# A change to a kernel

A Trainium2 kernel in raw Bass. Each change is traced through the code before it is run; then its result is given, and at the end why.

## The inputs

From the reference program:

~~~python
kernel_name = 'mk_flamingo_gated_d1_seqx_r2_970b48'
~~~

The reference program's inputs, by name, type and shape:

~~~text
x: float32 [2, 2048, 512]
ctx_1024: float32 [2, 77, 512]
mask_BxSxS2_ik0: int32 [2, 2048, 77]
g_xattn: float32 [1]
g_ffn: float32 [1]
L0_xattn_Wq: float32 [512, 512]
L0_xattn_bq: float32 [512]
L0_xattn_Wk: float32 [512, 512]
L0_xattn_bk: float32 [512]
L0_xattn_Wv: float32 [512, 512]
L0_xattn_bv: float32 [512]
L0_xattn_Wo: float32 [512, 512]
L0_xattn_bo: float32 [512]
L0_ffn_gate_w: float32 [8, 512]
L0_ffn_w1: float32 [8, 512, 2048]
L0_ffn_w2: float32 [8, 2048, 512]
~~~

## The kernel

This version passes the check below. Parts that the changes do not touch are left out, as marked.

~~~python
from contextlib import ExitStack
import numpy as np
import concourse.bass as bass
from concourse import mybir
F32 = mybir.dt.float32
F32R = mybir.dt.float32r
BF16 = mybir.dt.bfloat16
I32 = mybir.dt.int32
U32 = mybir.dt.uint32
ALU = mybir.AluOpType
ACT = mybir.ActivationFunctionType
AX = mybir.AxisListType
P = 128
BANK = 512
EPS = 1e-5
MASKED = -1.0e30
BITS = 30
BITS_PER_STEP = 3
CANDS = 2 ** BITS_PER_STEP - 1
STEPS = BITS // BITS_PER_STEP
def wait(eng, sem, value):
    if not isinstance(value, int) or value > 0:
        eng.wait_ge(sem, value)
class Tally:
    def __init__(self, sem):
        self.sem, self.n = sem, 0
    def mark(self, ins):
        ins.then_inc(self.sem, 1)
        self.n += 1
        return self.n
def flamingo_layer(nc, x, ctx_in, mask, g_xattn, g_ffn, Wq, bq, Wk, bk, Wv, bv, Wo, bo, gate_w, w1, w2, out):
    B, S, D = x.shape
    J = ctx_in.shape[1]
    E, _, F = w1.shape
    CAP = 2 * S // E
    KD = D // P
    KF = F // P
    TB = S // P
    NT = B * TB
    Q = 4
    NQ = NT // Q
    QB = NQ // B
    NC = CAP // P
    G = B * E
    BJ = B * J
    JE = J + E
    NV = 5
    SCALE = float(D) ** -0.5
# ... lines 49 to 52 left out
    xn_rows = [nc.dram_tensor(f"xn_rows{b}", [S, D], F32, kind="Internal").ap() for b in range(B)]
# ... lines 54 to 58 left out
    with whole:
        def sem(name):
            return whole.enter_context(nc.semaphore(name))
        def keep(name, shape, dt):
            return whole.enter_context(nc.sbuf_tensor(name, shape, dt))
        bank = [whole.enter_context(nc.psum_tensor(f"bank{i}", [P, BANK], F32)) for i in range(8)]
# ... lines 65 to 73 left out
        def choice(name, dt, shape=(P, TB, E)):
            return chooser.enter_context(nc.sbuf_tensor(name, list(shape), dt))
# ... lines 76 to 108 left out
        def first(name, shape, dt, stack=early):
            return stack.enter_context(nc.sbuf_tensor(name, shape, dt))
        with early:
# ... lines 112 to 160 left out
            x_s = first("x_s", [P, 3, Q, D], F32)
        weights = keep("weights", [P, KF, 4, D], F32R)
        W1_HIGH, W1_LOW, W2_HIGH, W2_LOW = range(4)
        hf = keep("hf", [P, 2, CAP], F32)
        hh = keep("hh", [P, 2, CAP], F32R)
        hl = keep("hl", [P, 2, CAP], F32R)
        raw1 = keep("raw1", [P, 2, KD, P], F32)
        raw2 = keep("raw2", [P, 2, D], F32)
        consts = sem("consts")
        pool_start = sem("pool_start")
# ... lines 171 to 174 left out
        gates_done = sem("gates_done")
        vo_sum = sem("vo_sum")
        x_in = [sem(f"x_in{i}") for i in range(3)]
        mask_in = sem("mask_in")
        x_summed = sem("x_summed")
        mean_ready = sem("mean_ready")
        squares_done = sem("squares_done")
        x1_stats = sem("x1_stats")
        pool_own = sem("pool_own")
        dve_own = sem("dve_own")
        normed1 = sem("normed1")
        deviated2 = sem("deviated2")
        normed2 = sem("normed2")
        turned = sem("turned")
        turn_out = sem("turn_out")
        scored = sem("scored")
        mask_ready = sem("mask_ready")
        sc_ready = sem("sc_ready")
        smax_ready = sem("smax_ready")
        exped = sem("exped")
        weighed = sem("weighed")
        routed = sem("routed")
        added = sem("added")
        logit_out = sem("logit_out")
        x1_out = [sem(f"x1_out{i}") for i in range(2)]
        xn_out = [sem(f"xn_out{i}") for i in range(2)]
        pdiff = sem("pdiff")
        pexped = sem("pexped")
        bit_count = sem("bit_count")
        bit_total = sem("bit_total")
        pick_in = sem("pick_in")
        pick_sum = sem("pick_sum")
        iotas = sem("iotas")
        w1_in = [sem(f"w1_in{i}") for i in range(2)]
        w2_in = [sem(f"w2_in{i}") for i in range(2)]
        w1_high = sem("w1_high")
        w2_high = sem("w2_high")
        w1_low = sem("w1_low")
        w2_low = sem("w2_low")
        hot = sem("hot")
        slots_sum = sem("slots_sum")
        slots_own = sem("slots_own")
        row_ready = sem("row_ready")
        slots_ready = sem("slots_ready")
        gathered = [sem(f"gathered{i}") for i in range(NC)]
        gathers = sem("gathers")
        scatters = sem("scatters")
        x_turned = sem("x_turned")
        x_high = sem("x_high")
        x_split = sem("x_split")
        h_sum = sem("h_sum")
        h_act = sem("h_act")
        h_high = sem("h_high")
        h_split = sem("h_split")
        y_sum = sem("y_sum")
        y_chunk = sem("y_chunk")
        y_act = sem("y_act")
        y_dve = sem("y_dve")
        scattered = [sem(f"scattered{i}") for i in range(NC)]
        block = whole.enter_context(nc.Block())
        steps = []
        def add(name, i, by, after=None):
            steps.append((name, i, by, None if after is None else step_at[after]))
            step_at[name, i] = len(steps) - 1
        step_at = {}
        by_turns = ["act", "dve"]
        add("cols", 0, "act")
        for b in range(B):
            add("ctx", b, by_turns[(b + 1) % 2])
        for k in range(KD):
            add("turn_k", k, by_turns[(k + 1) % 2])
        for h in range(2):
            add("kT", h, by_turns[(h + 1) % 2], ("turn_k", KD - 1))
        add("turn_v", 0, "dve")
        for h in range(2):
            add("qk", h, by_turns[h], ("kT", 1))
        add("cb", 0, "act", ("kT", 1))
        add("turn_v", 1, "dve")
        add("turn_v", 2, "act")
# ... lines 254 to 266 left out
        PREP_BANKS = (bank[0], bank[1], bank[5], bank[7])
        BC = 3 * KD
        needs_in = {"cols": (0, 5 * 16), "ctx": (1, 16), "turn_k": (2, 16), "qk": (3, 16), "turn_v": (4, 16),
                    "turn_o": (5, 16)}
        def wait_evacuated(eng, n):
            for by, done in (("act", prep_act), ("dve", prep_dve)):
                wait(eng, done, sum(step[2] == by for step in steps[:n + 1]))
        def prep_pe(pe):
            pe.wait_ge(consts, 1)
            for n, (name, i, _, after) in enumerate(steps):
# ... lines 277 to 280 left out
                if n >= 4:
                    wait_evacuated(pe, n - 4)
                if after is not None:
                    wait_evacuated(pe, after)
                if name == "cols":
# ... lines 286 to 297 left out
                elif name in ("kT", "vT"):
                    wt = wkT if name == "kT" else wvT
                    for h in range(2):
                        for k in range(KD):
# ... lines 302 to 334 left out
        def prep_out(eng, mine, is_act):
            def copy(dst, src, scale=None, bias=None):
                if is_act:
                    if bias is not None:
                        return eng.activation(dst, src, ACT.Identity, bias=bias)
                    return eng.activation(dst, src, ACT.Copy, scale=1.0 if scale is None else scale)
                if bias is not None:
                    return eng.tensor_scalar(dst, src, bias, None, ALU.add)
                if scale is not None:
                    return eng.tensor_scalar(dst, src, scale, None, ALU.mult)
                return eng.tensor_copy(dst, src)
            for n, (name, i, by, _) in enumerate(steps):
# ... lines 347 to 360 left out
                elif name in ("kT", "vT"):
                    eng.wait_ge(prep_act, 1)
                    for h in range(2):
                        c = 2 * i + h
                        at = c + (0 if name == "kT" else KD)
                        last = copy((kT if name == "kT" else vT)[:, c, :], bk[:, h * BJ:(h + 1) * BJ],
                                    bias=cols[:, at:at + 1])
                elif name == "cb":
# ... lines 369 to 394 left out
        for it in range(NQ + 1):
            turns += [("x", it, i) for i in range(Q) if it < NQ]
            turns += [("e", it - 1, 0)] if it >= 1 else []
            turns += [("s", it, 0)] if it < NQ else []
        turn_at = {t: n for n, t in enumerate(turns)}
        T_BANKS = (2, 3, 4)
        O_BANKS = (bank[0], bank[1])
        VG_BANK, SC_BANK, CHOICE_BANK = bank[5], bank[6], bank[7]
        CHOOSE_FROM, PLACES = QB + 1, 3
        def turn_bank(turn):
            return bank[T_BANKS[turn_at[turn] % 3]]
        def pe_bank_free(pe, turn):
            wait(pe, turn_out, turn_at[turn] - 2)
        def attention_pe(pe, between):
            for it in range(NQ + 1):
# ... lines 410 to 428 left out
                if q < NQ:
# ... lines 430 to 439 left out
                    last.then_inc(turned, 1)
                else:
                    between(it - 1, 2)
                for i in range(Q):
                    q = it - 1
                    if q >= 0:
                        b = q // QB
                        if i == 0:
                            if q == 0:
                                wait_evacuated(pe, len(steps) - 1)
                            pe.wait_ge(turn_out, turn_at["e", q, 0] + 1)
                            wait(pe, logit_out, q)
                        n = Q * q + i
                        wait(pe, added, n - 1)
                        pe.matmul(O_BANKS[n % 2][:, :], eT[:, q % 2, i * P:(i + 1) * P], vo[:, b, :],
                                  start=True, stop=True).then_inc(weighed, 1)
# ... lines 456 to 460 left out
                    if i == 1 and q < NQ:
                        pe.wait_ge(turn_out, turn_at["s", q, 0] + 1)
                        wait(pe, sc_ready, q)
                        for t in range(Q):
                            last = pe.transpose(SC_BANK[:, t * JE:(t + 1) * JE], sT[:, q % 2, t * P:(t + 1) * P],
# ... lines 466 to 470 left out
        def attention_act(act):
            def sums(q):
                act.wait_ge(x_in[q % 3], 16 * (q // 3 + 1))
                wait(act, squares_done, q)
                for i in range(Q):
                    last = act.activation(spare[:, i, :], x_s[:, q % 3, i, :], ACT.Copy,
                                          accum_out=xsum[:, q % 2, i:i + 1])
                last.then_inc(x_summed, 1)
                act.wait_ge(x_summed, q + 1)
                act.activation(xmean[:, q % 2, :], xsum[:, q % 2, :], ACT.Copy, scale=-1.0 / D).then_inc(mean_ready, 1)
            def squares(q):
                act.wait_ge(mean_ready, q + 1)
                wait(act, normed1, q - 1)
                for i in range(Q):
                    last = act.activation(spare[:, i, :], x_s[:, q % 3, i, :], ACT.Square,
                                          bias=xmean[:, q % 2, i:i + 1], accum_out=xvar[:, q % 2, i:i + 1])
                last.then_inc(squares_done, 1)
            sums(0)
            for it in range(NQ + 1):
# ... lines 490 to 499 left out
                if q >= 0:
                    act.wait_ge(turned, turn_at["e", q, 0] + 1)
                    wait(act, routed, q - 1)
                    act.wait_ge(consts, 3)
                    act.activation(eT[0:J, q % 2, :], turn_bank(("e", q, 0))[0:J, :], ACT.Copy).then_inc(turn_out, 1)
# ... lines 505 to 510 left out
                if q < NQ:
                    squares(q)
                    act.wait_ge(turned, turn_at["s", q, 0] + 1)
                    wait(act, scored, q - 1)
                    act.activation(sT[:, q % 2, :], turn_bank(("s", q, 0))[0:JE, :], ACT.Copy).then_inc(turn_out, 1)
                    if q + 1 < NQ:
# ... lines 517 to 523 left out
                                              bias=smaxn[:, q % 2, i:i + 1], accum_out=rsum[:, q % 2, i:i + 1])
                    last.then_inc(exped, 1)
        def attention_pool(pool):
            own = Tally(pool_own)
            def first_deviations(q):
                s = q % 2
                pool.wait_ge(squares_done, q + 1)
                own.mark(pool.tensor_scalar(norm1[:, s, 0, :], xvar[:, s, :], 1.0 / D, EPS, ALU.mult, ALU.add))
                pool.wait_ge(pool_own, own.n)
                pool.tensor_tensor(norm1[:, s, 1, :], norm1[:, s, 0, :], powers[:, :], ALU.pow).then_inc(normed1, 1)
            def second_deviations(q):
                mv, nm, s = mv2, norm2, q % 2
                own.mark(pool.tensor_scalar(nm[:, s, 0, :], mv[:, s, :, 1], EPS, None, ALU.add))
                own.mark(pool.tensor_scalar(nm[:, s, 1, :], mv[:, s, :, 0], -1.0, None, ALU.mult))
                pool.wait_ge(pool_own, own.n)
                pool.tensor_tensor(nm[:, s, 2, :], nm[:, s, 0, :], powers[:, :], ALU.pow).then_inc(deviated2, 1)
                pool.wait_ge(deviated2, q + 1)
                own.mark(pool.tensor_tensor(nm[:, s, 3, :], nm[:, s, 1, :], nm[:, s, 2, :], ALU.mult))
                pool.wait_ge(pool_own, own.n)
            def mask_biases(q):
                if q == 0:
                    pool.wait_ge(mask_in, 16)
                    wait_evacuated(pool, step_at["cb", 0])
                wait(pool, sc_ready, q - 1)
                wait(pool, mask_ready, q)
                own.mark(pool.tensor_scalar(mflag[:, :, :], mask_i[:, Q * q:Q * q + Q, :], 0.0, MASKED,
                                            ALU.is_equal, ALU.mult))
                pool.wait_ge(pool_own, own.n)
                pool.tensor_tensor(mbias[:, q % 2, :, :], mflag[:, :, :],
                                   cb[:, q // QB, :].unsqueeze(1).to_broadcast([P, Q, J]), ALU.add)\
                    .then_inc(mask_ready, 1)
            mask_biases(0)
            first_deviations(0)
            for it in range(NQ + 1):
                if it + 1 < NQ:
                    mask_biases(it + 1)
                if it == NQ:
                    for f in range(2):
                        weight_low_pool(pool, 0, f)
                    for c in range(NC):
                        gather_pool(pool, 0, 0, c)
                if it == 0:
                    first_deviations(1)
                q = it - 1
                if q >= 0:
                    pool.wait_ge(x1_stats, q + 1)
                    if q >= 2:
                        pool.wait_ge(logit_out, q - 1)
                        pool.wait_ge(xn_out[q % 2], 16 * (q // 2))
                    second_deviations(q)
                    for i in range(Q):
                        if i == Q // 2 and it + 1 < NQ:
                            first_deviations(it + 1)
                        pool.tensor_scalar(xn2[:, q % 2, i, :], x1[:, q % 2, i, :], norm2[:, q % 2, 2, i:i + 1],
                                           norm2[:, q % 2, 3, i:i + 1], ALU.mult, ALU.add).then_inc(normed2, 1)
        def attention_dve(dve, own, between):
            def step(ins):
                own.mark(ins)
                dve.wait_ge(dve_own, own.n)
            def logits_out(q):
                s = q % 2
                dve.wait_ge(routed, q + 1)
                step(dve.tensor_tensor(lg1[:, 0, :, :], VG_BANK[:, 0:Q * E].rearrange("p (i e) -> p i e", i=Q),
                                       rinv[:, s, :].unsqueeze(2).to_broadcast([P, Q, E]), ALU.mult))
                step(dve.tensor_tensor(lg1[:, 1, :, :], lg1[:, 0, :, :], xg1[:, s, :, :], ALU.add))
                dve.wait_ge(deviated2, q + 1)
                dve.tensor_tensor(logits[:, q // QB, (q % QB) * Q:(q % QB) * Q + Q, :], lg1[:, 1, :, :],
                                  norm2[:, s, 2, :].unsqueeze(2).to_broadcast([P, Q, E]), ALU.mult)\
                   .then_inc(logit_out, 1)
            def weigh(q, i):
                n = Q * q + i
                if i == 0:
                    dve.wait_ge(exped, q + 1)
                    step(dve.reciprocal(rinv[:, q % 2, :], rsum[:, q % 2, :]))
                    if q >= 2:
                        dve.wait_ge(x1_out[q % 2], 16 * (q // 2))
                        dve.wait_ge(normed2, Q * (q - 1))
                dve.wait_ge(weighed, n + 1)
                dve.scalar_tensor_tensor(out=x1[:, q % 2, i, :], in0=O_BANKS[n % 2][:, :],
                                         scalar=rinv[:, q % 2, i:i + 1], in1=x_s[:, q % 3, i, :],
                                         op0=ALU.mult, op1=ALU.add).then_inc(added, 1)
            for it in range(NQ + 1):
# ... lines 606 to 612 left out
                if q < NQ:
# ... lines 614 to 619 left out
                    for i in range(Q):
                        last = dve.scalar_tensor_tensor(out=sc[:, q % 2, i, :], in0=bk[:, i, 0:J],
                                                        scalar=norm1[:, q % 2, 1, i:i + 1],
                                                        in1=mbias[:, q % 2, i, :], op0=ALU.mult, op1=ALU.add)
                        own.mark(last) if i < Q - 1 else last.then_inc(sc_ready, 1)
                    dve.wait_ge(sc_ready, q + 1)
                    own.mark(dve.tensor_copy(xg1[:, q % 2, :, :], bk[:, :, J:JE]))
# ... lines 627 to 638 left out
                if 0 <= q < NQ:
# ... lines 640 to 645 left out
                    for i in range(Q):
                        last = dve.bn_aggr(mv2[:, q % 2, i, :], st2[:, i, :])
                        own.mark(last) if i < Q - 1 else last.then_inc(x1_stats, 1)
                between(it, 2)
            for c in (0, 1):
                split_tokens_dve(dve, 0, 0, c)
            logits_out(NQ - 1)
        def attention_over(eng):
            eng.wait_ge(logit_out, NQ)
            for i in range(2):
                eng.wait_ge(x1_out[i], 16 * (NQ // 2))
                eng.wait_ge(xn_out[i], 16 * (NQ // 2))
        NE = TB * E
        N_PIECES = STEPS + 2
        def flat(t):
            return t[:, :, :].rearrange("p t e -> p (t e)")
        def over_tiles(t):
            return t.unsqueeze(1).to_broadcast([P, TB, E])
        def tile_counts(dve, dst, flags):
            with nc.allow_low_precision(reason="counts up to 16"):
                return dve.tensor_reduce(dst, flags, AX.X, ALU.add)
        def choice_act(act, b):
            act.wait_ge(pdiff, b + 1)
            act.activation(flat(pexp), flat(prob), ACT.Exp).then_inc(pexped, 1)
        def choice_start_dve(dve, own, b):
            dve.wait_ge(logit_out, QB * (b + 1))
            lg = logits[:, b, :, :]
            own.mark(dve.tensor_reduce(pstat[:, 0, :], lg, AX.X, ALU.max))
            dve.wait_ge(dve_own, own.n)
            dve.tensor_tensor(prob[:, :, :], lg, pstat[:, 0, :].unsqueeze(2).to_broadcast([P, TB, E]),
                              ALU.subtract).then_inc(pdiff, 1)
        def choice_dve(dve, own, b, piece):
            def step(ins):
                own.mark(ins)
                dve.wait_ge(dve_own, own.n)
# ... lines 681 to 699 left out
            if piece < STEPS:
# ... lines 701 to 709 left out
                if b == 0:
                    reach.then_inc(bit_count, 1)
                else:
                    step(reach)
                if b == 1:
# ... lines 715 to 744 left out
        def running_place(pe, flags, at):
            d, f = CHOICE_BANK[:, at:at + NE], flat(flags)
            for s in range(1, TB):
                pe.matmul(d[:, s * E:], ones_m[:, :], f[:, 0:(TB - s) * E], start=(s == 1), stop=False,
                          skip_group_check=True)
            return pe.matmul(d, below_m[:, :], f, start=False, stop=True, skip_group_check=True)
        def choice_pe(pe, b, piece):
            if piece < STEPS:
# ... lines 753 to 756 left out
                if b == 0:
                    for t in range(TB):
                        last = pe.matmul(total.rearrange("p (c e) -> p c e", c=CANDS), ones_m[:, :],
                                         atleast[:, :, t, :],
                                         start=(t == 0), stop=(t == TB - 1))
                else:
                    last = pe.matmul(total, ones_m[:, :], count[:, :, :].rearrange("p c e -> p (c e)"),
                                     start=True, stop=True)
# ... lines 765 to 769 left out
                running_place(pe, tied, 0)
                pe.wait_ge(pick_in, 3 * b + 3)
                pe.matmul(CHOICE_BANK[:, 2 * NE:2 * NE + E], ones_m[:, :], count[:, 0, :], start=True, stop=True)\
                  .then_inc(pick_sum, 1)
        def beside_attention(do):
            def between(it, place):
                at = (it - CHOOSE_FROM) * PLACES + place
                if it == NQ and place > 0:
                    pieces = range(at, N_PIECES) if place == 1 else ()
                else:
                    pieces = range(at, at + 1) if 0 <= at < N_PIECES else ()
                for piece in pieces:
                    do(0, piece)
            return between
        H_BANKS = (bank[4], bank[5])
        Y_BANKS = (bank[0], bank[1], bank[2], bank[3])
        X_BANKS, SLOT_BANK = (bank[6], bank[7]), bank[7]
        LAG = 2
        AHEAD = 3
        def hidden_pe(pe, e, b, f, inside=None):
            n = e * 2 * KF + b * KF + f
            if f == 0:
                pe.wait_ge(x_split, (e * 2 + b + 1) * NC)
            if b == 0:
                pe.wait_ge(w1_low, e * KF + f + 1)
            wait(pe, h_act, n - 1)
            for k in range(KD):
                for part, xpart in ((W1_HIGH, xTh), (W1_HIGH, xTl), (W1_LOW, xTh)):
                    last = pe.matmul(H_BANKS[f % 2][:, :], weights[:, f, part, k * P:(k + 1) * P],
                                     xpart[:, b, k, :],
                                     start=(k == 0 and part == W1_HIGH and xpart is xTh),
                                     stop=(k == KD - 1 and part == W1_LOW))
                if k == 1 and inside is not None:
                    choice_pe(pe, 1, inside)
            last.then_inc(h_sum, 1)
        def output_pe(pe, e, b, f, inside=None):
            n = e * 2 * KF + b * KF + f
            pe.wait_ge(h_split, n + 1)
            if b == 0:
                pe.wait_ge(w2_low, e * KF + f + 1)
            if f == 0:
                wait(pe, y_act, (e * 2 + b) * 2)
                wait(pe, y_dve, (e * 2 + b) * 2)
            for c in range(NC):
                for hpart, part in ((hh, W2_HIGH), (hh, W2_LOW), (hl, W2_HIGH)):
                    last = pe.matmul(Y_BANKS[c][:, :], hpart[:, f % 2, c * P:(c + 1) * P], weights[:, f, part, :],
                                     start=(f == 0 and hpart is hh and part == W2_HIGH),
                                     stop=(f == KF - 1 and hpart is hl))
                if c == 0 and inside is not None:
                    choice_pe(pe, 1, inside)
                if f == KF - 1 and c < NC - 1:
                    last.then_inc(y_chunk, 1)
            last.then_inc(y_sum, 1)
        def slots_pe(pe, g):
            pe.wait_ge(hot, g + 1)
            for t in range(TB):
                last = pe.matmul(SLOT_BANK[:, 0:NC * NV], onehot[:, t, :],
                                 carried[:, t, :, :].rearrange("p c v -> p (c v)"),
                                 start=(t == 0), stop=(t == TB - 1))
            last.then_inc(slots_sum, 1)
        def tokens_pe(pe, g, c):
            pe.wait_ge(gathered[c], (g + 1) * 16)
            wait(pe, x_split, g * NC + c - 1)
            for k in range(KD):
                last = pe.transpose(X_BANKS[c % 2][:, k * P:(k + 1) * P], xg[:, c, k * P:(k + 1) * P], ident[:, :])
            last.then_inc(x_turned, 1)
        def hot_dve(dve, g, e, b):
            wait(dve, slots_sum, g)
            lo = slot_lo[:, b, :, bass.ds(e, 1)] if not isinstance(e, int) else slot_lo[:, b, :, e:e + 1]
            hi = slot_hi[:, b, :, bass.ds(e, 1)] if not isinstance(e, int) else slot_hi[:, b, :, e:e + 1]
            va = values[:, b, :, bass.ds(e, 1), :] if not isinstance(e, int) else values[:, b, :, e:e + 1, :]
            dve.tensor_tensor(onehot[:, :, :], iota_slot[:, :].unsqueeze(1).to_broadcast([P, TB, P]),
                              lo.to_broadcast([P, TB, P]), ALU.is_equal)
            dve.tensor_tensor(blockhot[:, :, :], iota_block[:, :].unsqueeze(1).to_broadcast([P, TB, NC]),
                              hi.to_broadcast([P, TB, NC]), ALU.is_equal).then_inc(slots_own, 1)
            dve.wait_ge(slots_own, g * 4 + 1)
            dve.tensor_tensor(carried[:, :, :, :], blockhot[:, :, :].unsqueeze(3).to_broadcast([P, TB, NC, NV]),
                              va.to_broadcast([P, TB, NC, NV]), ALU.mult).then_inc(hot, 1)
        def slots_dve(dve, g, e, b):
# ... lines 849 to 856 left out
            for c in range(NC):
                wait(dve, scattered[c], (g - 1) * 16)
            row = dve.scalar_tensor_tensor(out=slot_row[:, b, :], in0=got[:, :, 0], scalar=float(P),
                                           in1=got[:, :, 1], op0=ALU.mult, op1=ALU.add)
            if b == 0:
                row.then_inc(slots_ready, 1)
            else:
                row.then_inc(row_ready, 1)
                dve.wait_ge(row_ready, e + 1)
                dve.tensor_scalar(slot_source[:, :], slot_row[:, b, :], float(-b * S), None, ALU.add)\
                   .then_inc(slots_ready, 1)
        def first_tokens_act(act, c):
            act.wait_ge(x_turned, c + 1)
            act.activation(xTh[:, 0, :, c * P:(c + 1) * P],
                           X_BANKS[c % 2][:, :].rearrange("p (k t) -> p k t", k=KD), ACT.Copy).then_inc(x_high, 1)
        def split_tokens_dve(dve, g, b, c):
            src = X_BANKS[c % 2][:, :].rearrange("p (k t) -> p k t", k=KD)
            high, low = xTh[:, b, :, c * P:(c + 1) * P], xTl[:, b, :, c * P:(c + 1) * P]
            if not (isinstance(g, int) and g == 0):
                dve.wait_ge(x_turned, g * NC + c + 1)
                dve.tensor_copy(high, src).then_inc(x_high, 1)
            dve.wait_ge(x_high, g * NC + c + 1)
            dve.tensor_tensor(low, src, high.bitcast(F32), ALU.subtract).then_inc(x_split, 1)
        def split_hidden_dve(dve, e, b, f):
            n = e * 2 * KF + b * KF + f
            dve.wait_ge(h_act, n + 1)
            wait(dve, y_sum, n - 1)
            dve.tensor_copy(hh[:, f % 2, :], hf[:, f % 2, :]).then_inc(h_high, 1)
            dve.wait_ge(h_high, n + 1)
            dve.tensor_tensor(hl[:, f % 2, :], hf[:, f % 2, :], hh[:, f % 2, :].bitcast(F32), ALU.subtract)\
               .then_inc(h_split, 1)
        def gelu_act(act, e, b, f):
            n = e * 2 * KF + b * KF + f
            act.wait_ge(h_sum, n + 1)
            wait(act, h_split, n - 1)
            act.activation(hf[:, f % 2, :], H_BANKS[f % 2][:, :], ACT.Gelu).then_inc(h_act, 1)
        def output_rows(eng, e, b, c, done):
            g = e * 2 + b
            if c < NC - 1:
                eng.wait_ge(y_chunk, g * (NC - 1) + c + 1)
            else:
                eng.wait_ge(y_sum, e * 2 * KF + (b + 1) * KF)
            wait(eng, scattered[c], g * 16)
            gate = slot_gate[:, b, 1, c:c + 1]
            if eng is nc.scalar:
                ins = eng.activation(y[:, c, :], Y_BANKS[c][:, :], ACT.Copy, scale=gate)
            else:
                ins = eng.tensor_scalar(y[:, c, :], Y_BANKS[c][:, :], gate, None, ALU.mult)
            ins.then_inc(done, 1)
        def weight_high_act(act, e, f):
            n = e * KF + f
            used = (e - 1) * 2 * KF + KF + f + 1
            wait(act, h_sum, used)
            wait(act, y_sum, used)
            act.wait_ge(w1_in[f % 2], e * (KF // 2) * 16 + (f // 2 + 1) * 16)
            act.activation(weights[:, f, W1_HIGH, :], raw1[:, f % 2, :, :].rearrange("p k f -> p (k f)"),
                           ACT.Copy).then_inc(w1_high, 1)
            act.wait_ge(w2_in[f % 2], e * (KF // 2) * 16 + (f // 2 + 1) * 16)
            act.activation(weights[:, f, W2_HIGH, :], raw2[:, f % 2, :], ACT.Copy).then_inc(w2_high, 1)
        def weight_low_pool(pool, e, f):
            n = e * KF + f
            pool.wait_ge(w1_high, n + 1)
            pool.tensor_tensor(weights[:, f, W1_LOW, :], raw1[:, f % 2, :, :].rearrange("p k f -> p (k f)"),
                               weights[:, f, W1_HIGH, :].bitcast(F32), ALU.subtract)\
                .then_inc(w1_low, 1)
            pool.wait_ge(w2_high, n + 1)
            pool.tensor_tensor(weights[:, f, W2_LOW, :], raw2[:, f % 2, :], weights[:, f, W2_HIGH, :].bitcast(F32),
                               ALU.subtract)\
                .then_inc(w2_low, 1)
        def gather_pool(pool, g, b, c):
            pool.wait_ge(slots_ready, g + 1)
            wait(pool, x_turned, (g - 1) * NC + c + 1)
            if isinstance(g, int) and g == 0:
                for i in range(2):
                    pool.wait_ge(xn_out[i], 16 * (QB // 2))
            pool.sem_inc(gathers, 1)
            source = slot_row[:, 0, c:c + 1] if b == 0 else slot_source[:, c:c + 1]
            pool.indirect_dma_start(xg[:, c, :], None, xn_rows[b],
                                    bass.IndirectOffsetOnAxis(ap=source, axis=0))\
                .then_inc(gathered[c], 16)
        def scatter_pool(pool, e, b, c):
            g = e * 2 + b
            done, at = (y_act, c) if c < 2 else (y_dve, c - 2)
            pool.wait_ge(done, g * 2 + at + 1)
            for other in range(NC):
                wait(pool, scattered[other], g * 16)
            pool.sem_inc(scatters, 1)
            pool.indirect_dma_start(out_rows, bass.IndirectOffsetOnAxis(ap=slot_row[:, b, c:c + 1], axis=0),
                                    y[:, c, :], None, compute_op=ALU.add).then_inc(scattered[c], 16)
        USUAL = (1, 3, (4, 6, 8, 10), (6, 8, 10, 12))
        FIRST = (11, 12, (12, 12, 12, 12), (14, 14, 15, 15))
        def next_group(e, b):
            return (e, 1) if b == 0 else (e + 1, 0)
        def very_first(e, b):
            return isinstance(e, int) and e == 0 and b == 0
        def choice_piece(e, b, f):
            return f if very_first(e, b) and 1 <= f < N_PIECES else None
        def plan(e, b):
            return FIRST if very_first(e, b) else USUAL
        def new_weights(e, b, f, final):
            if isinstance(e, int) and e == 0 and b == 0:
                return [(0, f + AHEAD)] if f + AHEAD < KF else []
            if b == 0 and f < LAG and not (isinstance(e, int) and e == 0):
                return [(e, KF - LAG + f)]
            if b == 1 and f >= LAG and not final:
                return [(e + 1, f - LAG)]
            return []
        def expert_pe(pe, e, final):
            for b in range(B):
                end = final and b == B - 1
                ne, nb = next_group(e, b)
                g = e * 2 + b + 1
                hot_at, slots_at, gather_at, turn_at_f = plan(e, b)
                for f in range(KF):
                    if f + 1 < KF:
                        hidden_pe(pe, e, b, f + 1, 0 if very_first(e, b) and f == 0 else None)
                    if not end and f == slots_at:
                        slots_pe(pe, g)
                    for c in range(NC):
                        if not end and turn_at_f[c] == f:
                            tokens_pe(pe, g, c)
                    if f + 1 == KF and not end and not very_first(e, b):
                        hidden_pe(pe, ne, nb, 0)
                    output_pe(pe, e, b, f, choice_piece(e, b, f))
                    if f + 1 == KF and very_first(e, b):
                        hidden_pe(pe, ne, nb, 0)
        def expert_dve(dve, own, e, final):
            for b in range(B):
                end = final and b == B - 1
                ne, nb = next_group(e, b)
                g = e * 2 + b + 1
                hot_at, slots_at, gather_at, turn_at_f = plan(e, b)
                for f in range(KF):
                    if choice_piece(e, b, f) is not None:
                        choice_dve(dve, own, 1, choice_piece(e, b, f))
                    if f + 1 < KF:
                        split_hidden_dve(dve, e, b, f + 1)
                    if not end:
                        if f == hot_at:
                            hot_dve(dve, g, ne, nb)
                        if f == slots_at:
                            slots_dve(dve, g, ne, nb)
                        for c in range(NC):
                            if turn_at_f[c] == f:
                                split_tokens_dve(dve, g, nb, c)
                    if f + 1 == KF and not end:
                        split_hidden_dve(dve, ne, nb, 0)
                for c in (2, 3):
                    output_rows(dve, e, b, c, y_dve)
        def expert_act(act, e, final):
            for b in range(B):
                end = final and b == B - 1
                ne, nb = next_group(e, b)
                for f in range(KF):
                    if f + 1 < KF:
                        gelu_act(act, e, b, f + 1)
                    elif not end:
                        gelu_act(act, ne, nb, 0)
                    for chunk in new_weights(e, b, f, final):
                        weight_high_act(act, *chunk)
                for c in (0, 1):
                    output_rows(act, e, b, c, y_act)
        def expert_pool(pool, e, final):
            for b in range(B):
                end = final and b == B - 1
                ne, nb = next_group(e, b)
                g = e * 2 + b + 1
                hot_at, slots_at, gather_at, turn_at_f = plan(e, b)
                for f in range(KF):
                    for chunk in new_weights(e, b, f, final):
                        weight_low_pool(pool, *chunk)
                    for c in range(NC):
                        if not end and gather_at[c] == f:
                            gather_pool(pool, g, nb, c)
                for c in range(NC):
                    scatter_pool(pool, e, b, c)
        def load_weights(sp, e, f):
            n = e * KF + f
            wait(sp, w1_low, n - 1)
            sp.dma_start(raw1[:, f % 2, :, :], w1_v[e, :, :, f * P:(f + 1) * P] if isinstance(e, int) else
                         w1_v[bass.ds(e, 1), :, :, f * P:(f + 1) * P].rearrange("o p k f -> (o p) k f"))\
              .then_inc(w1_in[f % 2], 16)
            wait(sp, w2_low, n - 1)
            sp.dma_start(raw2[:, f % 2, :], w2_v[e, :, f, :] if isinstance(e, int) else
                         w2_v[bass.ds(e, 1), :, f, :].rearrange("o p d -> (o p) d"))\
              .then_inc(w2_in[f % 2], 16)
        CONSTS = 5 + CANDS
        @block.sync
        def _(sp):
            small = [(bias_rows[0:KD, :], bk.rearrange("(c p) -> c p", p=P)),
                     (bias_rows[KD:2 * KD, :], bv.rearrange("(c p) -> c p", p=P)),
                     (bias_rows[2 * KD:3 * KD, :], bq.rearrange("(c p) -> c p", p=P)),
                     (bo_all[:, :], bo.rearrange("(a d) -> a d", a=1).to_broadcast([J, D])),
                     (gate_raw[:, :], gate_w)]
            sp.dma_start(raw_k[:, :, :], Wk.rearrange("(c p) e -> p c e", p=P)).then_inc(lin[2], 16)
            for dst, src in small:
                sp.dma_start(dst, src).then_inc(lin[0], 16)
            sp.dma_start(ctx_raw[:, :, :], ctx_in.rearrange("b j d -> j b d")).then_inc(lin[1], 16)
            sp.dma_start(x_s[:, 0, :, :], x_q[0]).then_inc(x_in[0], 16)
            sp.dma_start(raw_q[:, :, :], Wq.rearrange("(c p) e -> p c e", p=P)).then_inc(lin[3], 16)
            sp.dma_start(raw_v[:, :, :], Wv.rearrange("(c p) e -> p c e", p=P)).then_inc(lin[4], 16)
            sp.dma_start(x_s[:, 1, :, :], x_q[1]).then_inc(x_in[1], 16)
            sp.dma_start(raw_o[:, :, :], Wo.rearrange("(c p) e -> p c e", p=P)).then_inc(lin[5], 16)
            sp.dma_start(mask_i[:, :, :], mask_v).then_inc(mask_in, 16)
            sp.dma_start(x_s[:, 2, :, :], x_q[2]).then_inc(x_in[2], 16)
            for q in range(NQ):
                if q + 1 == NQ:
                    for f in (2, 3):
                        load_weights(sp, 0, f)
                sp.wait_ge(added, Q * q + Q)
                if q + 3 < NQ:
                    sp.dma_start(x_s[:, q % 3, :, :], x_q[q + 3]).then_inc(x_in[q % 3], 16)
                elif q + 3 < NQ + 2:
                    load_weights(sp, 0, q + 3 - NQ)
                sp.dma_start(out_q[q], x1[:, q % 2, :, :]).then_inc(x1_out[q % 2], 16)
                sp.wait_ge(normed2, Q * q + Q)
                sp.dma_start(xn_q[q // QB][q % QB], xn2[:, q % 2, :, :]).then_inc(xn_out[q % 2], 16)
            for f in range(4, KF):
                load_weights(sp, 0, f)
            with sp.Fori(1, E) as e:
                for f in range(KF):
                    load_weights(sp, e, f)
            for c in range(NC):
                sp.wait_ge(scattered[c], 16 * G)
        @block.gpsimd
        def _(pool):
            pool.dma_start(gates_raw[:, 0:1], g_xattn.rearrange("(a o) -> a o", o=1).to_broadcast([P, 1]))\
                .then_inc(lin[6], 16)
            pool.dma_start(gates_raw[:, 1:2], g_ffn.rearrange("(a o) -> a o", o=1).to_broadcast([P, 1]))\
                .then_inc(lin[6], 16)
            pool.memset(ident[:, :], 0.0).then_inc(pool_start, 1)
            pool.memset(powers[:, :], -0.5).then_inc(pool_start, 1)
            pool.memset(vo[:, :, :], 0.0).then_inc(pool_start, 1)
            pool.memset(vg[:, :, :], 0.0).then_inc(pool_start, 1)
            pool.wait_ge(pool_start, 1)
            pool.affine_select(out=ident[:, :], in_=ident[:, :], compare_op=ALU.not_equal, fill=1.0, base=0,
                               pattern=[[-1, P]], channel_multiplier=1).then_inc(consts, 1)
            pool.memset(mean_m[:, :], 1.0 / D).then_inc(consts, 1)
            pool.wait_ge(pool_start, 4)
            pool.memset(eT[:, :, :], 0.0).then_inc(consts, 1)
            pool.memset(ones_m[:, :], 1.0).then_inc(consts, 1)
            pool.memset(below_m[:, :], 1.0).then_inc(pool_start, 1)
            for c in range(CANDS):
                pool.memset(bit_table[:, 0, c, :], (c + 1) << (BITS - BITS_PER_STEP)).then_inc(consts, 1)
            pool.wait_ge(pool_start, 5)
            pool.affine_select(out=below_m[:, :], in_=below_m[:, :], compare_op=ALU.is_gt, fill=0.0, base=0,
                               pattern=[[1, P]], channel_multiplier=-1).then_inc(consts, 1)
            pool.iota(vrow_i[:, :], pattern=[[1, NT]], base=0, channel_multiplier=0).then_inc(iotas, 1)
            pool.iota(vpar_i[:, :], pattern=[[1, 1]], base=0, channel_multiplier=1).then_inc(iotas, 1)
            pool.iota(iota_i[:, :], pattern=[[1, P]], base=0, channel_multiplier=0).then_inc(iotas, 1)
            attention_pool(pool)
            weight_low_pool(pool, 0, 2)
            attention_over(pool)
            expert_pool(pool, 0, False)
            with pool.Fori(1, E - 1) as e:
                expert_pool(pool, e, False)
            expert_pool(pool, E - 1, True)
        @block.scalar
        def _(act):
            act.wait_ge(lin[6], 32)
            act.activation(gates[:, :], gates_raw[:, :], ACT.Tanh).then_inc(gates_done, 1)
            prep_out(act, prep_act, True)
            attention_act(act)
            act.wait_ge(scored, NQ)
            weight_high_act(act, 0, 2)
            for c in range(NC):
                first_tokens_act(act, c)
            choice_act(act, 1)
            act.activation(spare_gate[:, :], gates[:, 0:1], ACT.Gelu)
            act.wait_ge(added, Q * NQ)
            gelu_act(act, 0, 0, 0)
            attention_over(act)
            expert_act(act, 0, False)
            with act.Fori(1, E - 1) as e:
                expert_act(act, e, False)
            expert_act(act, E - 1, True)
        @block.vector
        def _(dve):
            own = Tally(dve_own)
            prep_out(dve, prep_dve, False)
            dve.wait_ge(iotas, 3)
            for b in range(B):
                own.mark(dve.tensor_copy(values[:, b, :, :, 0],
                                         vrow_i[:, b * TB:(b + 1) * TB].unsqueeze(2).to_broadcast([P, TB, E])))
                own.mark(dve.tensor_copy(values[:, b, :, :, 1],
                                         vpar_i[:, 0:1].unsqueeze(2).to_broadcast([P, TB, E])))
            own.mark(dve.tensor_copy(iota_slot[:, :], iota_i[:, :]))
            own.mark(dve.tensor_scalar(iota_block[:, :], iota_i[:, 0:NC], 1.0, None, ALU.add))
            dve.wait_ge(consts, CONSTS)
            for s in range(1, STEPS):
                own.mark(dve.tensor_scalar(bit_table[:, s, :, :], bit_table[:, 0, :, :], BITS_PER_STEP * s, None,
                                           ALU.logical_shift_right))
# ... lines 1149 to 1159 left out
        def _(pe):
            prep_pe(pe)
            attention_pe(pe, beside_attention(lambda b, n: choice_pe(pe, b, n)))
            slots_pe(pe, 0)
            for c in range(NC):
                tokens_pe(pe, 0, c)
            hidden_pe(pe, 0, 0, 0)
            pe.wait_ge(logit_out, NQ)
            expert_pe(pe, 0, False)
            with pe.Fori(1, E - 1) as e:
                expert_pe(pe, e, False)
            expert_pe(pe, E - 1, True)
INPUTS = ["x", "ctx_1024", "mask_BxSxS2_ik0", "g_xattn", "g_ffn", "L0_xattn_Wq", "L0_xattn_bq", "L0_xattn_Wk",
          "L0_xattn_bk", "L0_xattn_Wv", "L0_xattn_bv", "L0_xattn_Wo", "L0_xattn_bo", "L0_ffn_gate_w", "L0_ffn_w1",
          "L0_ffn_w2"]
def kernel(**inputs):
# ... lines 1176 to 1179 left out
    for name in INPUTS:
        a = np.ascontiguousarray(inputs[name])
        arrays[f"in_{name}"] = a
        args.append(nc.dram_tensor(f"in_{name}", a.shape, mybir.dt.from_np(a.dtype), kind="ExternalInput").ap())
    shape = inputs["x"].shape
    args.append(nc.dram_tensor("layer_out", shape, F32, kind="ExternalOutput").ap())
# ... lines 1186 to 1189 left out
~~~

## The check

Each version is built for the chip and then run in the instruction-level simulator with its race detector on. The run must end, and the outputs must be finite and agree with the reference within bounds. A version can fail by a data race, a semaphore race, a deadlock, NaN or inf, wrong values, a read of memory that it has not written, or a refusal by the build. The simulator fills memory that was never written with NaN and refuses most reads of bytes that still belong to an earlier tile.

## Change 1, to the kernel above

~~~diff
--- before.py
+++ after.py
@@ -560,6 +560,7 @@
                 if it == NQ:
                     for f in range(2):
                         weight_low_pool(pool, 0, f)
+                        weight_low2(pool, 0, f)
                     for c in range(NC):
                         gather_pool(pool, 0, 0, c)
                 if it == 0:
@@ -919,8 +920,10 @@
             pool.tensor_tensor(weights[:, f, W1_LOW, :], raw1[:, f % 2, :, :].rearrange("p k f -> p (k f)"),
                                weights[:, f, W1_HIGH, :].bitcast(F32), ALU.subtract)\
                 .then_inc(w1_low, 1)
-            pool.wait_ge(w2_high, n + 1)
-            pool.tensor_tensor(weights[:, f, W2_LOW, :], raw2[:, f % 2, :], weights[:, f, W2_HIGH, :].bitcast(F32),
+        def weight_low2(eng, e, f):
+            n = e * KF + f
+            eng.wait_ge(w2_high, n + 1)
+            eng.tensor_tensor(weights[:, f, W2_LOW, :], raw2[:, f % 2, :], weights[:, f, W2_HIGH, :].bitcast(F32),
                                ALU.subtract)\
                 .then_inc(w2_low, 1)
         def gather_pool(pool, g, b, c):
@@ -991,6 +994,8 @@
                         choice_dve(dve, own, 1, choice_piece(e, b, f))
                     if f + 1 < KF:
                         split_hidden_dve(dve, e, b, f + 1)
+                    for chunk in new_weights(e, b, f, final):
+                        weight_low2(dve, *chunk)
                     if not end:
                         if f == hot_at:
                             hot_dve(dve, g, ne, nb)
@@ -1106,6 +1111,7 @@
             pool.iota(iota_i[:, :], pattern=[[1, P]], base=0, channel_multiplier=0).then_inc(iotas, 1)
             attention_pool(pool)
             weight_low_pool(pool, 0, 2)
+            weight_low2(pool, 0, 2)
             attention_over(pool)
             expert_pool(pool, 0, False)
             with pool.Fori(1, E - 1) as e:
~~~

### Trace

1. The hunks in order.
- `attention_pool`, at `it == NQ`: adds `weight_low2(pool, 0, f)` for f = 0, 1.
- `weight_low_pool`: split. The `W1_LOW` half stays. The `w2_high` wait, the `W2_LOW` subtraction from `raw2` and the `w2_low` increment move to `weight_low2(eng, e, f)`.
- `expert_dve`: adds `weight_low2(dve, *chunk)` for each `new_weights` chunk, after `split_hidden_dve`.
- Pool block: adds `weight_low2(pool, 0, 2)`.

2. Operands. Vector reads `raw2[:, f % 2, :]` and `weights[:, f, W2_HIGH, :].bitcast(F32)`, and writes the F32R slice `W2_LOW`. All lie in SBUF on 128 partitions, with subtract as the operation. `split_hidden_dve` has the same operand kinds. No bank or allocation is added, so the operands are legal.

3. Coverage. Pool makes chunks 0, 1 and 2. In group (0,0), `[(0, f + AHEAD)]` with AHEAD = 3 gives Vector chunk 3 at f = 0, chunk 4 at f = 1, and so on to KF-1. In group (0,1), f = 2 gives (1,0), and f = KF-1 gives (1,KF-3). The next expert's f = 0, 1 give KF-2 and KF-1. Each chunk has exactly one low W2 write, and the total count is unchanged.

4. Is there a cycle through Vector's new wait? At f = 0 Vector needs `w2_high` ≥ 4. ACT issues that after `gelu_act(0,0,1)`, which needs `h_split` ≥ 0. Load 3 needs `w1_low` ≥ 2 and `w2_low` ≥ 2, both of which Pool supplies during attention. At f = 12, chunk 15 needs load 15, with `w1_low` ≥ 14; Pool supplies that at its f = 10, before its gathers at 12. Vector's following `slots_dve` is therefore reachable.
At (0,1), f = 6, chunk (1,4) makes ACT wait `y_sum` ≥ KF+5, which is output f = 4 of that group. Its hidden split was made by Vector at f = 3. At e ≥ 1, f = 1, the wait is for the previous group's last output, whose inputs are already split. No cycle appears.

5. Old contents of `W2_LOW`. The high copy waits `wait(act, y_sum, used)`, covering the last PE reader of the previous expert's chunk. Vector then waits for `w2_high`. This write-after-read pair closes.

6. Semaphore `w2_low` formerly had one incrementing engine, Pool, so its count named a chunk. Now Pool makes increments 0, 1 and 2 and Vector makes 3 onward. Question: is Pool's increment for chunk 2 ordered before Vector's for chunk 3?
Vector's side: `eng.wait_ge(w2_high, 4)`. ACT's chunk 3 waits `w1_in[1]` and `w2_in[1]` ≥ 32. `load_weights(sp, 0, 3)` waits `w1_low` ≥ 2 and `w2_low` ≥ 2, hence chunks 0 and 1 only. The preceding split waits `h_act` ≥ 2. That comes from hidden f = 1, whose PE wait is `w1_low` ≥ 2, again without chunk 2.
Token splits need the four gathers, but Pool issues these before `weight_low_pool(pool, 0, 2)`. ACT's `attention_over` waits on `logit_out` and output DMAs, not on Pool's low halves.
Pool's side: `weight_low2(pool, 0, 2)` follows the gathers and waits `w2_high` ≥ 3. It is not awaited by any step leading to Vector's chunk 3.

7. Consequence for waits. After chunks 0 and 1 the count is 2. If Vector finishes chunk 3 first, it becomes 3 while chunk 2 is incomplete. `output_pe(0,0,2)` waits `w2_low` ≥ 3 and means chunk 2; before it, `hidden_pe(0,0,3)` waits `w1_low` ≥ 4, which Pool raises after that chunk. `load_weights(sp, 0, 4)` also waits `w2_low` ≥ 3, which either increment can satisfy, before overwriting `raw2[:, 0]`, which Pool may still be reading for chunk 2. Usual timing may favour Pool, yet no line establishes the order. The Trainium skill's architecture overview says engines run in parallel with their own streams and synchronize only through semaphores.

8. Could the omitted code supply the order? The unseen Vector block before `expert_dve` is left out, as are parts of `attention_dve`, `choice_dve` and others. The printed producers show no semaphore other than `w1_low` and `w2_low` that Pool raises after this chunk and before the group's scatters, and the printed Vector waits use neither. The omitted lines are not guessed at.

9. Later handovers. For chunk 4 onward all `w2_low` increments are Vector's, in one stream. SP's buffer reuse is then counted correctly once the first three Pool increments have landed. The fault is confined to the Pool-to-Vector handover.

10. Weighing. Operands, coverage, old contents and deadlock close. The shared `w2_low` does not: threshold 3 can be met by Pool's chunk 2 or Vector's unordered chunk 3. A possible overwrite of `raw2` follows from that same ambiguity. The forecast is a semaphore race at the `w2_low` handover, ahead of any data race.

Verdict before the run: it fails with a semaphore race (chance of passing: 10 in 100).

### Result

The version failed with a semaphore race.

~~~text
SemaphoreRace: DVE (I-2826) increments semaphore 156:w2_low from 3 to 4 and is not ordered after SP (I-118)'s wait for it >= 3, which can be met by Pool (I-642) (incremented it to 3) and also by this update: on hardware the wait may pass after either.
~~~

## Trying a fix

Steps 6 and 7 found it: the DVE's `w2_low` increment from 3 to 4 is chunk 3, Pool's to 3 is chunk 2, SP's wait >= 3 guards load 4. Chunk n must wait for n earlier increments; `weight_low2` serves both engines and cures every threshold.

~~~diff
--- before.py
+++ after.py
@@ -924,4 +924,5 @@
             n = e * KF + f
             eng.wait_ge(w2_high, n + 1)
+            wait(eng, w2_low, n)
             eng.tensor_tensor(weights[:, f, W2_LOW, :], raw2[:, f % 2, :], weights[:, f, W2_HIGH, :].bitcast(F32),
                                ALU.subtract)\
~~~

Vector's chunk 3 now waits for `w2_low` >= 3, reachable only through Pool's chunk 2, so its increment is ordered after the one that SP and PE count. Pool reaches chunk 2 after its gathers and needs nothing from `expert_dve`, so no cycle appears. Later waits are on Vector's own earlier increments. The remaining risks are a register-valued wait inside the loop and a fault in left-out lines; both look small. Chance of passing: 88 in 100.

The patched version passed the check.

The run confirms that the order added in `weight_low2` removes the race and brings no deadlock; the patched version was not run on a chip. It cures the fault. "Chunk n must wait for n earlier increments" is too wide: only chunk 3 crosses engines, so one wait for 3 before Vector's chunk 3 in `expert_dve` would do, untested. Given up is the overlap of Vector's chunk 3 with Pool's chunk 2.

## Why change 1 failed

An increment that could meet a wait for at least a count in place of one that the wait counted must be ordered after that wait, or after the increments that the wait counted. Vector's increment for chunk 3 is ordered neither after SP's wait for 3 nor after Pool's increment for chunk 2, so either engine's increment can meet that wait. In the passing kernel Pool alone raised `w2_low`, in chunk order, so each threshold named a chunk.

A chip could be harmed: the Trainium skill's architecture overview says engines run in parallel and synchronize only through semaphores, so the DMA could overwrite `raw2` early. Wrong values on a chip: not run.

The trace in hindsight. Steps 6 and 7 decided it.

Step 8 is false in "no semaphore other than `w1_low` and `w2_low` that Pool raises after this chunk and before the group's scatters". In group (0,0), `gather_pool` at f = 12 also raises `gathers` and `gathered[c]`. Those gathers wait for `slots_ready` ≥ 2, which Vector raises at its f = 12, after its chunk 3 at f = 0, so they cannot order it and the finding stands.

Step 8 also left the omitted Vector lines open; the message settles that they supply no such order. Step 4's finding of no cycle is supported by the patched version passing, which keeps the moved work on Vector and adds a wait to it.

To carry over. When part of a stream of counted increments moves to another engine, take the first increment on the new engine and the last on the old one. For each wait whose threshold either could meet, check that the new engine's increment is ordered after the old engine's last one or after the wait itself.
